# A change to a kernel

A Trainium2 kernel in raw Bass. Each change is traced through the code before it is run; then its result is given, and at the end why.

## The inputs

From the reference program:

~~~python
kernel_name = 'mk_xattn_ffn_d1_seqx_r8_b7cc3f'
~~~

The reference program's inputs, by name, type and shape:

~~~text
x: float32 [64, 64, 128]
ctx_1024: float32 [64, 64, 128]
mask_1x1xSxS2_ik0: int32 [1, 1, 64, 64]
L0_xattn_Wq: float32 [128, 128]
L0_xattn_bq: float32 [128]
L0_xattn_Wk: float32 [128, 128]
L0_xattn_bk: float32 [128]
L0_xattn_Wv: float32 [128, 128]
L0_xattn_bv: float32 [128]
L0_xattn_Wo: float32 [128, 128]
L0_xattn_bo: float32 [128]
L0_ffn_Wr: float32 [128, 8]
L0_ffn_br: float32 [8]
L0_ffn_ln_g: float32 [128]
L0_ffn_ln_b: float32 [128]
L0_ffn_W1: float32 [8, 128, 512]
L0_ffn_b1: float32 [8, 512]
L0_ffn_W2: float32 [8, 512, 128]
L0_ffn_b2: float32 [8, 128]
~~~

## The kernel

This version passes the check below. Parts that the changes do not touch are left out, as marked.

~~~python
from contextlib import ExitStack
import numpy as np
import concourse.bass as bass
from concourse import mybir
F32, BF16, I32 = mybir.dt.float32, mybir.dt.bfloat16, mybir.dt.int32
ALU = mybir.AluOpType
ACT = mybir.ActivationFunctionType
AX = mybir.AxisListType
NB, S, D, H = 64, 64, 128, 16
DK = D // H
E, F = 8, 512
T = NB * S
P = 128
NP = T // P
FC = F // P
SLOTS = (T + E * (P - 1)) // P
DUMMY = T
EPS = 1e-5
MASKED = -1e9
RW = D + 4
OW = E + D
RT = OW + 5
WP = F + FC * D + FC + D
GP = 4
NG = NP // GP
UNITS = [(GP * g, GP) for g in range(NG - 1)] + [(NP - 4, 3), (NP - 1, 1)]
NU = len(UNITS)
UR = 4
FIRST, LAST = -10, NP + 9
def wait(eng, sem, value):
    if value > 0:
        eng.wait_ge(sem, value)
def group_ops(step):
    ops = []
    for name, lead in (("k", 5), ("v", 4), ("xnT", 3), ("q", 2)):
        for g in range(NG):
            if step == (0 if (name, g) in (("k", 1), ("v", 0)) else GP * g - lead):
                ops.append((name, g))
    return ops
def unit_at(step, lag):
    return next((u for u, (first, n) in enumerate(UNITS) if first + n - 1 + lag == step), None)
def unit_of(p):
    return next(u for u, (first, n) in enumerate(UNITS) if first <= p < first + n)
def ranked_at(step):
    return next((u for u, (first, n) in enumerate(UNITS) if first + n - 1 + (9 if u < NU - 3 else 8) == step), None)
def part(u, m):
    n = UNITS[u][1]
    return range(0, min(n, 2) if n == GP else n) if m == 0 else range(2, n if n == GP else 2)
def group_at(step, lead):
    g, rest = divmod(step + lead, GP)
    return g if rest == 0 and 0 <= g < NG else None
def fill_order():
    bank = {6: [], 7: []}
    for i in range(FIRST, LAST):
        if 0 <= i - 2 < NP:
            bank[6].append(("pv", i - 2))
        bank[7] += group_ops(i)
        if 0 <= i < 3:
            bank[6].append(("weights", i))
        for name, u in (("o0", unit_at(i, 3)), ("o1", unit_at(i, 4)), ("r", ranked_at(i)), ("onT", unit_at(i, 2))):
            if u is not None and (name != "o1" or len(part(u, 1))):
                bank[6].append((name, u))
    return {key: n + 1 for b in bank for n, key in enumerate(bank[b])}
def build(nc, x, xT, ctxT, mask, wa, wb, wc, wpk, out):
    rows = nc.dram_tensor("rows_dram", [E * T + P, RW], F32).ap()
    blocks = rows[0:E * T, :].rearrange("(e j t) c -> j t e c", e=E, t=P)
    fills = fill_order()
    with ExitStack() as ctx:
        def sb(name, shape, dt=F32):
            return ctx.enter_context(nc.sbuf_tensor(name, shape, dt))
        def sem(name):
            return ctx.enter_context(nc.semaphore(name))
# ... lines 73 to 75 left out
        Wk, bk, bq, bv, bo, gcol, bcol = Wa[:, 0:D], *(Wa[:, D + n:D + n + 1] for n in range(6))
        Wq, Wv = Wb[:, 0:D], Wb[:, D:2 * D]
        Wox, Wo, Wr = Wc[:, 0:OW], Wc[:, OW:OW + D], Wc[:, OW + D:OW + D + E]
        bo_r, br_r = Wc[:, OW + D + E:2 * OW + D + E], Wc[:, 2 * OW + D + E:2 * OW + D + 2 * E]
        Wrc = sb("Wrc", [P, E])
        idle = sb("idle", [P, 512], BF16)
        bqs = sb("bqs", [P, 1])
        bo_e = sb("bo_e", [P, OW])
        ident = sb("ident", [P, P])
        eye2 = sb("eye2", [P, 2, S], BF16)
        before = sb("before", [P, P], BF16)
# ... lines 87 to 98 left out
        X = sb("X", [P, NP, D])
        XT = sb("XT", [P, T])
        C = sb("C", [P, T])
# ... lines 102 to 106 left out
        xn = sb("xn", [P, 2, GP, D])
        xnT = sb("xnT", [P, GP * P])
        QT = sb("QT", [P, 2, GP * P])
        KT = sb("KT", [P, 2, GP * P])
        Kb = sb("Kb", [P, 3, 4, P])
        VB = sb("VB", [P, 3, 2 * GP, H // 2, 2, DK + 1])
        Pr = sb("Pr", [P, 2, H * S])
        mx = sb("mx", [P, 2, H])
        PT = sb("PT", [P, 2, H * S])
        rsum = sb("rsum", [P, 2, H])
        On = sb("On", [P, 8, D])
        OT = sb("OT", [P, GP * P])
        xb = sb("xb", [P, 2, GP, OW])
# ... lines 120 to 127 left out
        lex = sb("lex", [P, 2, GP, E])
        lsum = sb("lsum", [P, 2, GP])
        cand = sb("cand", [P, 2, GP, E])
        cmx = sb("cmx", [P, 2, GP])
        oh = sb("oh", [P, 2, GP + 1, E], BF16)
        pt2 = sb("pt2", [P, 2, GP, E])
# ... lines 134 to 148 left out
        R, NW, LA, NA = 6, 3, 2, 2
        xh = sb("xh", [P, 2, P])
        WA = sb("WA", [P, E, WP])
        WR = sb("WR", [P, NW, WP])
        G = sb("G", [P, R, RW])
# ... lines 154 to 157 left out
        ps = ctx.enter_context(nc.psum_tensor("ps", [P, 8, 512], F32))
# ... lines 159 to 161 left out
        psR = ps[:, 6, 0:GP * E]
        s_wa, s_wb, s_wc, s_mask = (sem(f"w_in_{n}") for n in "abcm")
# ... lines 164 to 166 left out
        s_const, s_cdve, s_tab = sem("consts"), sem("dve_consts"), sem("table_steps")
        s_idle = sem("idle_operand")
        s_bqs, s_pen, s_wrc, s_bo = sem("bqs_ready"), sem("penalty_ready"), sem("router_weights"), sem("output_bias")
        x_in = [sem(f"x_in{g}") for g in range(NG)]
        t_in = [sem(f"xT_in{g}") for g in range(NG)]
        c_in = [sem(f"c_in{g}") for g in range(NG)]
        filled = {b: sem(f"bank{b}_filled") for b in (4, 5, 6, 7)}
        freed = {b: sem(f"bank{b}_read") for b in (4, 5, 6, 7)}
        s_st1, s_ag1, s_ve1, s_rs1, s_nm1, s_xn = (sem(n) for n in (
            "ln1_stats", "ln1_moments", "ln1_var_eps", "ln1_rstd", "ln1_shift", "xn"))
# ... lines 177 to 180 left out
        s_lgm, s_lg, s_lmx, s_lsub, s_cand, s_cmx, s_oh, s_seen, s_lex, s_ls, s_gate, s_pt2, s_pos, s_tok = (sem(n) for n in (
            "scaled_logits", "logits", "top_logit", "logits_shifted", "candidates", "first_candidate", "one_hot", "seen",
            "gate_exp", "gate_sum", "gate", "place_parts", "places", "token_ids"))
# ... lines 184 to 192 left out
        def nth(*key):
            return fills[key]
        def last_o(u):
            return nth("o1" if len(part(u, 1)) else "o0", u)
        def rows_out(u):
            return 16 * sum(UNITS[w][1] for w in range(u % UR, u + 1, UR))
        def w1_of(s, c):
            return WR[:, s % NW, P * c:P * c + P]
        def w2_of(s, c):
            return WR[:, s % NW, F + D * c:F + D * c + D]
        def b1_of(s, c):
            return WR[:, s % NW, F + FC * D + c:F + FC * D + c + 1]
        def b2_of(s):
            return WR[:, s % NW, F + FC * D + FC:WP]
        def h_ps(s, c):
            b, k = (0, c) if c < NA else (1, c - NA)
            return ps[:, 2 * (s % 2) + b, P * k:P * k + P]
        @block.sync
        def _(sp):
            def fill(j):
                wait(sp, s_fill[j % 4], 16 * (j // 4))
                sp.dma_start(blocks[j], empty[:, None, :].to_broadcast([P, E, RW])).then_inc(s_fill[j % 4], 16)
            def tokens(g):
                return slice(GP * P * g, GP * P * (g + 1))
            def load_x(g):
                sp.dma_start(X[:, GP * g:GP * g + GP, :], x[tokens(g), :].rearrange("(k t) d -> t k d", t=P)).then_inc(x_in[g], 16)
            def load_c(g):
                sp.dma_start(C[:, tokens(g)], ctxT[:, tokens(g)]).then_inc(c_in[g], 16)
            def load_t(g):
                sp.dma_start(XT[:, tokens(g)], xT[:, tokens(g)]).then_inc(t_in[g], 16)
# ... lines 223 to 257 left out
        def _(pool):
# ... lines 259 to 276 left out
            def settle(bound):
                g.reg_alu(bound, bound, (1 << 16) - 1, ALU.bitwise_and)
# ... lines 279 to 297 left out
            def scatter(u, k):
                p, r = UNITS[u][0] + k, u % UR
                pool.wait_ge(s_fill[p % 4], 16 * (p // 4 + 1))
                settle(last_row)
                g.indirect_dma_start(out=rows, out_offset=bass.IndirectOffsetOnAxis(ap=posi[:, r, k:k + 1], axis=0),
                                     in_=row[:, r, k, E:E + RW], in_offset=None, bounds_check=last_row,
                                     oob_is_err=False).then_inc(r_out[r], 16)
            for i in range(FIRST, LAST):
# ... lines 306 to 328 left out
                                    in1=bo_e[:, None, E:OW].to_broadcast([P, n, D]), op=ALU.add).then_inc(s_xb, 1)
                for u, (first, n) in enumerate(UNITS):
                    late = u >= NU - 3
                    at = i - (first + n - 1 + (9 if late else 10))
                    if at == 0:
                        pool.wait_ge(s_nm2, u + 1)
                        pool.wait_ge(s_tok, u + 1)
                        pool.wait_ge(s_gate, u + 1)
                        pool.wait_ge(s_pos, u + 1)
                    for k in range(n) if late and at == 0 else [at] if not late and 0 <= at < n else []:
                        scatter(u, k)
                if (u := unit_at(i, 5)) is not None:
                    first, n = UNITS[u]
                    pool.wait_ge(s_ve2, 2 * u + 2)
                    g.tensor_tensor(out=row[:, u % UR, 0:n, OW + 3:RT], in0=ve2[:, u % 2, 0:n, :],
# ... lines 344 to 354 left out
        def _(act):
# ... lines 356 to 359 left out
            scale = float(DK) ** -0.5
            act.wait_ge(s_wa, 16)
            a.activation(bqs[:], bq, ACT.Copy, scale=scale).then_inc(s_bqs, 1)
            for i in range(FIRST, LAST):
                if (u := unit_at(i, 3)) is not None:
                    act.wait_ge(filled[6], nth("onT", u))
                    if u >= 1:
                        act.wait_ge(filled[6], last_o(u - 1))
                    n = UNITS[u][1]
                    a.activation(OT[:, 0:P * n], ps[:, 6, 0:P * n], ACT.Copy).then_inc(freed[6], 1)
                if 0 <= i - 1 < NP:
                    p = i - 1
                    for m in range(2):
                        act.wait_ge(filled[4 + m], p + 1)
                        if m == 0 and p >= 2:
                            act.wait_ge(filled[6], nth("pv", p - 2))
                        a.activation(PT[:, p % 2, 512 * m:512 * m + 512], ps[:, 4 + m, :], ACT.Copy).then_inc(freed[4 + m], 1)
                if 0 <= i < NP:
                    act.wait_ge(s_sub, i + 1)
                    wait(act, s_pen, 3 if i == 0 else 0)
                    a.activation(Pr[:, i % 2, :], Pr[:, i % 2, :], ACT.Exp, scale=rowany[:, 0:1]).then_inc(s_p, 1)
# ... lines 381 to 391 left out
                for gr in (g for name, g in group_ops(i) if name == "v"):
                    act.wait_ge(filled[7], nth("v", gr))
                    if gr >= 3:
                        act.wait_ge(filled[6], nth("pv", GP * (gr - 2) - 1))
                    wait(act, s_cdve, 2 if gr == 0 else 0)
                    for h2 in range(2):
                        src = ps[64 * h2:64 * h2 + 64, 7, :].rearrange("k (b j d) -> k b j d", b=2 * GP, d=DK)
                        last = a.activation(VB[64 * h2:64 * h2 + 64, gr % 3, :, :, h2, 0:DK], src, ACT.Copy)
                    last.then_inc(freed[7], 1)
                for gr in (g for name, g in group_ops(i) if name == "xnT"):
                    act.wait_ge(filled[7], nth("xnT", gr))
                    if gr >= 1:
# ... lines 404 to 407 left out
                    wait(act, s_s, GP * (gr - 1))
                    wait(act, s_bqs, 1 if gr == 0 else 0)
                    a.activation(QT[:, gr % 2, :], ps[:, 7, :], ACT.Identity, bias=bqs[:, 0:1], scale=scale).then_inc(freed[7], 1)
                if (u := unit_at(i, 7)) is not None:
                    act.wait_ge(s_lsub, u + 1)
                    wait(act, s_ls, u)
                    n = UNITS[u][1]
# ... lines 415 to 417 left out
            def stage_w1(s):
                ex = act.value_load(slot[0:1, 0, s:s + 1], min_val=0, max_val=E - 1)
                wait(act, b_up, s - NW + 1)
                a.activation(WR[:, s % NW:s % NW + 1, 0:F], WA[:, bass.ds(ex, 1), 0:F], ACT.Copy).then_inc(b_w1, 1)
# ... lines 422 to 438 left out
        def _(dve):
# ... lines 440 to 446 left out
            def stats1(p):
                dve.wait_ge(x_in[p // GP], 16)
                v.bn_stats(out=st1[:, p % 4, :], in_=X[:, p, :]).then_inc(s_st1, 1)
            def moments1(p):
                dve.wait_ge(s_st1, p + 1)
                v.bn_aggr(out=mv1[:, p // GP % 2, p % GP, :], in_=st1[:, p % 4, :]).then_inc(s_ag1, 1)
            def residual(u, m):
                ks = part(u, m)
                if not ks:
                    return
                lo, hi = ks[0], ks[-1] + 1
                dve.wait_ge(filled[6], nth(f"o{m}", u))
                dve.wait_ge(s_xb, u + 1)
                wait(dve, s_bo, 2 if u == m == 0 else 0)
                if m == 0 and u >= UR:
                    dve.wait_ge(r_out[u % UR], rows_out(u - UR))
                v.tensor_tensor(out=row[:, u % UR, lo:hi, 0:OW], in0=psO[:, 0:hi - lo, :],
                                in1=xb[:, u % 2, lo:hi, :], op=ALU.add).then_inc(freed[6], 1)
            def stats2(u, m):
                for k in part(u, m):
                    dve.wait_ge(freed[6], nth(f"o{m}", u))
                    v.bn_stats(out=st2[:, k, :], in_=row[:, u % UR, k, E:OW]).then_inc(s_st2, 1)
            def moments2(u, m):
                for k in part(u, m):
                    dve.wait_ge(s_st2, UNITS[u][0] + k + 1)
                    v.bn_aggr(out=mv2[:, u % 2, k, :], in_=st2[:, k, :]).then_inc(s_ag2, 1)
            def attn_consts():
                dve.wait_ge(s_const, 9)
                v.tensor_reduce(out=hmask[:], in_=hm16[:].rearrange("p (g i) -> p i g", i=4), axis=AX.X,
                                op=ALU.max).then_inc(s_cdve, 1)
                dve.wait_ge(s_mask, 16)
                v.tensor_scalar(maskf[:], maski[:], 0, None, ALU.not_equal).then_inc(s_pen, 1)
                dve.wait_ge(s_pen, 1)
                v.tensor_reduce(out=rowany[:], in_=maskf[:], axis=AX.X, op=ALU.max).then_inc(s_pen, 1)
                v.tensor_scalar(pen[:], maskf[:, None, :].to_broadcast([P, 4, S]), -1.0, -MASKED, ALU.add, ALU.mult).then_inc(s_pen, 1)
            for i in range(FIRST, LAST):
                if i == 1:
                    dve.wait_ge(filled[6], nth("weights", 0))
                    v.tensor_tensor(out=Wrc[:], in0=Wr, in1=ps[:, 6, 0:E], op=ALU.subtract).then_inc(freed[6], 1)
                if i == 2:
                    dve.wait_ge(filled[6], nth("weights", 1))
                    v.tensor_copy(Wox[:, 0:E], ps[:, 6, 0:E]).then_inc(freed[6], 1)
                if i == 3:
                    dve.wait_ge(filled[6], nth("weights", 2))
                    v.tensor_tensor(out=bo_e[:], in0=bo_r, in1=ps[:, 6, 0:OW], op=ALU.add).then_inc(freed[6], 1)
                    dve.wait_ge(freed[6], nth("weights", 2))
                    for q in range(2):
                        v.tensor_copy(xb[:, q, :, 0:E], bo_e[:, None, 0:E].to_broadcast([P, GP, E])).then_inc(s_bo, 1)
                if (u := unit_at(i, 4)) is not None:
                    residual(u, 0)
                if (u := unit_at(i, 5)) is not None:
                    residual(u, 1)
                if (u := ranked_at(i - 1)) is not None:
                    n = UNITS[u][1]
                    dve.wait_ge(filled[6], nth("r", u))
                    v.tensor_tensor(out=pt2[:, u % 2, 0:n, :], in0=psR[:, 0:E * n].rearrange("p (k e) -> p k e", e=E), in1=oh[:, u % 2, 1:n + 1, :],
                                    op=ALU.mult).then_inc(freed[6], 1)
                if 0 <= i < NP:
                    dve.wait_ge(s_s, i + 1)
                    v.tensor_reduce(out=mx[:, i % 2, :], in_=psS.rearrange("p g (i k) -> p g i k", k=S), axis=AX.X,
# ... lines 507 to 509 left out
                    o = psPV.rearrange("p (h d) -> p h d", d=DK + 1)
                    dve.wait_ge(filled[6], nth("pv", p))
                    v.reciprocal(rsum[:, p % 2, :, None], o[:, :, DK:DK + 1]).then_inc(s_rc, 1)
                if (u := ranked_at(i - 1)) is not None:
                    n = UNITS[u][1]
                    dve.wait_ge(s_lex, u + 1)
                    v.tensor_reduce(out=lsum[:, u % 2, 0:n], in_=lex[:, u % 2, 0:n, :], axis=AX.X, op=ALU.add).then_inc(s_ls, 1)
                if 0 <= i - 2 < NP:
                    p = i - 2
                    dve.wait_ge(s_rc, p + 1)
# ... lines 520 to 527 left out
                                    in0=psS.rearrange("p g (i k) -> p g i k", k=S),
                                    in1=mx[:, i % 2, :].rearrange("p (g i) -> p g i", g=4)[:, :, :, None].to_broadcast([P, 4, 4, S]),
                                    op=ALU.subtract).then_inc(s_sub, 1)
                if (gr := group_at(i, 7)) is not None:
                    dve.wait_ge(s_rs1, gr + 1)
                    v.scalar_tensor_tensor(out=nm1[:, gr % 2, :], in0=mv1[:, gr % 2, :, 0], scalar=-1.0, in1=rs1[:, gr % 2, :],
                                           op0=ALU.mult, op1=ALU.mult).then_inc(s_nm1, 1)
                if (u := ranked_at(i - 1)) is not None:
                    n = UNITS[u][1]
                    dve.wait_ge(freed[6], nth("r", u))
                    with nc.allow_low_precision(reason="whole numbers below 2 ** 24, summed in fp32"):
                        v.tensor_reduce(out=posi[:, u % UR, 0:n], in_=pt2[:, u % 2, 0:n, :], axis=AX.X, op=ALU.add).then_inc(s_pos, 1)
                    dve.wait_ge(s_ls, u + 1)
                    v.reciprocal(row[:, u % UR, 0:n, OW + 2:OW + 3], lsum[:, u % 2, 0:n, None]).then_inc(s_gate, 1)
                if (u := unit_at(i, 6)) is not None:
                    n = UNITS[u][1]
                    dve.wait_ge(s_rs2, u + 1)
                    v.tensor_tensor(out=lgm[:, u % 2, 0:n, :], in0=row[:, u % UR, 0:n, 0:E], in1=row[:, u % UR, 0:n, OW + 4:RT].to_broadcast([P, n, E]),
# ... lines 546 to 549 left out
                    v.tensor_tensor(out=lg[:, u % 2, 0:n, :], in0=lgm[:, u % 2, 0:n, :], in1=br_r[:, None, :].to_broadcast([P, n, E]), op=ALU.add).then_inc(s_lg, 1)
                    dve.wait_ge(s_lg, u + 1)
                    v.tensor_reduce(out=lmx[:, u % 2, 0:n], in_=lg[:, u % 2, 0:n, :], axis=AX.X, op=ALU.max).then_inc(s_lmx, 1)
                if (u := unit_at(i, 7)) is not None:
                    n = UNITS[u][1]
                    dve.wait_ge(s_lmx, u + 1)
                    wait(dve, s_lex, u)
# ... lines 557 to 560 left out
                                           op0=ALU.is_equal, op1=ALU.mult).then_inc(s_cand, 1)
                    dve.wait_ge(s_cand, u + 1)
                    v.tensor_reduce(out=cmx[:, u % 2, 0:n], in_=cand[:, u % 2, 0:n, :], axis=AX.X, op=ALU.max).then_inc(s_cmx, 1)
                if (u := unit_at(i, 8)) is not None:
                    n = UNITS[u][1]
                    dve.wait_ge(s_oh, u + 1)
                    if u >= 1:
                        dve.wait_ge(filled[6], nth("r", u - 1))
                    with nc.allow_low_precision(reason="whole numbers up to 256"):
                        v.tensor_reduce(out=oh[:, (u + 1) % 2, 0, :], in_=oh[:, u % 2, 0:n + 1, :].rearrange("p k e -> p e k"),
                                        axis=AX.X, op=ALU.add).then_inc(s_seen, 1)
                if (u := unit_at(i, 4)) is not None:
                    stats2(u, 0)
                if (u := unit_at(i, 5)) is not None:
                    stats2(u, 1)
                pairs1 = [GP * gr + 2 * m + k for m in range(2) for k in range(2)
                          if (gr := group_at(i, 10 - m)) is not None]
                for p in pairs1:
                    stats1(p)
                if (u := unit_at(i, 7)) is not None:
                    n = UNITS[u][1]
                    dve.wait_ge(s_cmx, u + 1)
                    if u >= 2:
                        dve.wait_ge(filled[6], nth("r", u - 2))
                    v.tensor_tensor(out=oh[:, u % 2, 1:n + 1, :], in0=cand[:, u % 2, 0:n, :], in1=cmx[:, u % 2, 0:n, None].to_broadcast([P, n, E]),
                                    op=ALU.is_equal).then_inc(s_oh, 1)
                if (u := unit_at(i, 4)) is not None:
                    moments2(u, 0)
                if (u := unit_at(i, 5)) is not None:
                    moments2(u, 1)
                for p in pairs1:
                    moments1(p)
# ... lines 593 to 595 left out
                    v.tensor_scalar(ve1[:, gr % 2, :], mv1[:, gr % 2, :, 1], EPS, None, ALU.add).then_inc(s_ve1, 1)
                    if gr == 0:
                        attn_consts()
                if (u := unit_at(i, 5)) is not None:
                    first, n = UNITS[u]
                    dve.wait_ge(s_ag2, first + n)
                    wait(dve, s_rs2, u - 1)
# ... lines 603 to 606 left out
            def link(ins):
                k[0] += 1
                ins.then_inc(s_tab, 1)
                dve.wait_ge(s_tab, base + k[0])
# ... lines 611 to 631 left out
            def stage_w2(s):
                ex = dve.value_load(slot[0:1, 0, s:s + 1], min_val=0, max_val=E - 1)
                wait(dve, b_dn, s - NW + 1)
                wait(dve, b_ra, NA * (s - NW + 1))
                v.tensor_copy(WR[:, s % NW:s % NW + 1, F:WP], WA[:, bass.ds(ex, 1), F:WP]).then_inc(b_w2, 1)
            stage_w2(0)
            stage_w2(1)
            def norm(t):
                q = t % R
                dve.wait_ge(g_in[q], 16 * (t // R + 1))
                wait(dve, b_tx, t - 1)
                v.tensor_scalar(xh[:, t % 2, :], G[:, q, 0:D], G[:, q, D + 3:D + 4], G[:, q, D:D + 1],
                                ALU.mult, ALU.add).then_inc(b_xh, 1)
# ... lines 645 to 667 left out
        def _(pe):
            mm = nc.tensor.matmul
            def spin(n):
                for _ in range(n):
                    mm(ps[:, 0, :], idle[:, 0:P], idle[:], start=True, stop=True, skip_group_check=True)
            pe.wait_ge(s_idle, 1)
            spin(11)
            for i in range(FIRST, LAST):
                if 0 <= i < NP:
                    q, c = i // GP % 2, P * (i % GP)
# ... lines 678 to 693 left out
                if 0 <= i - 2 < NP:
                    p = i - 2
                    pe.wait_ge(freed[4], p + 1)
                    pe.wait_ge(freed[5], p + 1)
                    pe.wait_ge(freed[7], nth("v", p // GP))
                    wait(pe, freed[6], nth("pv", p) - 1)
                    for j in range(H // 2):
                        for b in range(2):
# ... lines 702 to 712 left out
                            last = nc.tensor.transpose(ps[:, 4 + m, 128 * j:128 * j + 128],
                                                       Pr[:, p % 2, 128 * (4 * m + j):128 * (4 * m + j) + 128], ident[:])
                        last.then_inc(filled[4 + m], 1)
                for gr in (g for name, g in group_ops(i) if name == "k"):
                    pe.wait_ge(c_in[gr], 16)
                    wait(pe, s_wa, 16 if gr == 0 else 0)
                    wait(pe, freed[7], nth("k", gr) - 1)
                    mm(ps[:, 7, :], Wk, C[:, GP * P * gr:GP * P * (gr + 1)], start=True, stop=True).then_inc(filled[7], 1)
                for gr in (g for name, g in group_ops(i) if name == "v"):
                    wait(pe, freed[7], nth("v", gr) - 1)
                    for b in range(2 * GP):
                        for h2 in range(2):
                            last = mm(ps[64 * h2:64 * h2 + 64, 7, 64 * b:64 * b + 64],
                                      C[:, GP * P * gr + 64 * b:GP * P * gr + 64 * b + 64],
                                      Wv.rearrange("p (j t d) -> p j t d", t=2, d=DK)[:, :, h2, :],
                                      start=True, stop=True, skip_group_check=True)
                    last.then_inc(filled[7], 1)
                for gr in (g for name, g in group_ops(i) if name == "xnT"):
                    wait(pe, s_const, 5 if gr == 0 else 0)
                    spin(9 if gr == 0 else 0)
                    pe.wait_ge(s_xn, GP * (gr + 1))
                    wait(pe, freed[7], nth("xnT", gr) - 1)
                    for k in range(GP):
                        last = nc.tensor.transpose(ps[:, 7, P * k:P * k + P], xn[:, gr % 2, k, :], ident[:])
                    last.then_inc(filled[7], 1)
                for gr in (g for name, g in group_ops(i) if name == "q"):
                    wait(pe, s_wb, 16 if gr == 0 else 0)
                    wait(pe, freed[7], nth("q", gr) - 1)
                    mm(ps[:, 7, :], Wq, xnT[:], start=True, stop=True).then_inc(filled[7], 1)
                if i == 0:
                    pe.wait_ge(s_const, 11)
                    pe.wait_ge(s_wc, 16)
                    mm(ps[:, 6, 0:E], avg[:], Wr, start=True, stop=True).then_inc(filled[6], 1)
                if i == 1:
                    pe.wait_ge(freed[6], nth("weights", 0))
                    mm(ps[:, 6, 0:E], Wo, Wrc[:], start=True, stop=True).then_inc(filled[6], 1)
                if i == 2:
                    pe.wait_ge(freed[6], nth("weights", 2) - 1)
                    mm(ps[:, 6, 0:OW], bv.to_broadcast([P, P]), Wox, start=True, stop=False, skip_group_check=True)
                    mm(ps[:, 6, 0:E], bo.to_broadcast([P, P]), Wrc[:], start=False, stop=True, skip_group_check=True).then_inc(filled[6], 1)
# ... lines 753 to 777 left out
                    for k in range(n):
                        last = nc.tensor.transpose(ps[:, 6, P * k:P * k + P], On[:, (first + k) % 8, :], ident[:])
                    last.then_inc(filled[6], 1)
            pe.wait_ge(s_seen, NU)
            mm(ps[0:1, 7, 0:E], ones[:, 0:1], oh[:, NU % 2, 0, :], start=True, stop=True).then_inc(s_tot, 1)
            pe.wait_ge(s_slot, 1)
            for s in range(-1, SLOTS + 1):
# ... lines 785 to 809 left out
_NAMES = ["x", "xT", "ctxT", "mask", "wa", "wb", "wc", "wpk"]
def kernel(**inputs):
# ... lines 812 to 816 left out
    laid = {
        "x": a["x"].reshape(T, D), "xT": a["x"].reshape(T, D).T, "ctxT": a["ctx_1024"].reshape(T, D).T,
        "mask": np.tile(a["mask_1x1xSxS2_ik0"].reshape(S, S), (2, 1)),
# ... lines 820 to 833 left out
    for n in _NAMES:
        arrays[f"in_{n}"] = np.ascontiguousarray(laid[n])
        aps.append(nc.dram_tensor(f"in_{n}", arrays[f"in_{n}"].shape, mybir.dt.from_np(arrays[f"in_{n}"].dtype),
                                  kind="ExternalInput").ap())
    out = nc.dram_tensor("out_0", (T, D), F32, kind="ExternalOutput").ap()
# ... lines 839 to 842 left out
~~~

## The check

Each version is built for the chip and then run in the instruction-level simulator with its race detector on. The run must end, and the outputs must be finite and agree with the reference within bounds. A version can fail by a data race, a semaphore race, a deadlock, NaN or inf, wrong values, a read of memory that it has not written, or a refusal by the build. The simulator fills memory that was never written with NaN and refuses most reads of bytes that still belong to an earlier tile.

## Change 1, to the kernel above

~~~diff
--- before.py
+++ after.py
@@ -26,23 +26,20 @@
 UNITS = [(GP * g, GP) for g in range(NG - 1)] + [(NP - 4, 3), (NP - 1, 1)]
 NU = len(UNITS)
 UR = 4
-FIRST, LAST = -10, NP + 9
+FIRST, LAST = -10, NP + 7
 def wait(eng, sem, value):
     if value > 0:
         eng.wait_ge(sem, value)
 def group_ops(step):
-    ops = []
-    for name, lead in (("k", 5), ("v", 4), ("xnT", 3), ("q", 2)):
-        for g in range(NG):
-            if step == (0 if (name, g) in (("k", 1), ("v", 0)) else GP * g - lead):
-                ops.append((name, g))
-    return ops
+    early = {("k", 0): -4, ("k", 1): 0, ("v", 0): None, ("v", 1): None}
+    return [(name, g) for name, lead in (("k", 5), ("v", 4), ("xnT", 3), ("q", 2)) for g in range(NG)
+            if step == early.get((name, g), GP * g - lead)]
 def unit_at(step, lag):
     return next((u for u, (first, n) in enumerate(UNITS) if first + n - 1 + lag == step), None)
 def unit_of(p):
     return next(u for u, (first, n) in enumerate(UNITS) if first <= p < first + n)
 def ranked_at(step):
-    return next((u for u, (first, n) in enumerate(UNITS) if first + n - 1 + (9 if u < NU - 3 else 8) == step), None)
+    return next((u for u, (first, n) in enumerate(UNITS) if first + n - 1 + (9 if u < NU - 3 else 7) == step), None)
 def part(u, m):
     n = UNITS[u][1]
     return range(0, min(n, 2) if n == GP else n) if m == 0 else range(2, n if n == GP else 2)
@@ -55,8 +52,10 @@
         if 0 <= i - 2 < NP:
             bank[6].append(("pv", i - 2))
         bank[7] += group_ops(i)
-        if 0 <= i < 3:
-            bank[6].append(("weights", i))
+        if 0 <= i < 2:
+            bank[6].append(("v", i))
+        if 2 <= i < 5:
+            bank[6].append(("weights", i - 2))
         for name, u in (("o0", unit_at(i, 3)), ("o1", unit_at(i, 4)), ("r", ranked_at(i)), ("onT", unit_at(i, 2))):
             if u is not None and (name != "o1" or len(part(u, 1))):
                 bank[6].append((name, u))
@@ -329,7 +328,7 @@
                                     in1=bo_e[:, None, E:OW].to_broadcast([P, n, D]), op=ALU.add).then_inc(s_xb, 1)
                 for u, (first, n) in enumerate(UNITS):
                     late = u >= NU - 3
-                    at = i - (first + n - 1 + (9 if late else 10))
+                    at = i - (first + n - 1 + (7 if late else 10))
                     if at == 0:
                         pool.wait_ge(s_nm2, u + 1)
                         pool.wait_ge(s_tok, u + 1)
@@ -337,7 +336,7 @@
                         pool.wait_ge(s_pos, u + 1)
                     for k in range(n) if late and at == 0 else [at] if not late and 0 <= at < n else []:
                         scatter(u, k)
-                if (u := unit_at(i, 5)) is not None:
+                if (u := unit_at(i, 4)) is not None:
                     first, n = UNITS[u]
                     pool.wait_ge(s_ve2, 2 * u + 2)
                     g.tensor_tensor(out=row[:, u % UR, 0:n, OW + 3:RT], in0=ve2[:, u % 2, 0:n, :],
@@ -360,13 +359,12 @@
             scale = float(DK) ** -0.5
             act.wait_ge(s_wa, 16)
             a.activation(bqs[:], bq, ACT.Copy, scale=scale).then_inc(s_bqs, 1)
+            def copy_v(gr, bank):
+                for h2 in range(2):
+                    src = ps[64 * h2:64 * h2 + 64, bank, :].rearrange("k (b j d) -> k b j d", b=2 * GP, d=DK)
+                    last = a.activation(VB[64 * h2:64 * h2 + 64, gr % 3, :, :, h2, 0:DK], src, ACT.Copy)
+                last.then_inc(freed[bank], 1)
             for i in range(FIRST, LAST):
-                if (u := unit_at(i, 3)) is not None:
-                    act.wait_ge(filled[6], nth("onT", u))
-                    if u >= 1:
-                        act.wait_ge(filled[6], last_o(u - 1))
-                    n = UNITS[u][1]
-                    a.activation(OT[:, 0:P * n], ps[:, 6, 0:P * n], ACT.Copy).then_inc(freed[6], 1)
                 if 0 <= i - 1 < NP:
                     p = i - 1
                     for m in range(2):
@@ -374,6 +372,16 @@
                         if m == 0 and p >= 2:
                             act.wait_ge(filled[6], nth("pv", p - 2))
                         a.activation(PT[:, p % 2, 512 * m:512 * m + 512], ps[:, 4 + m, :], ACT.Copy).then_inc(freed[4 + m], 1)
+                if 0 <= i < 2:
+                    act.wait_ge(filled[6], nth("v", i))
+                    wait(act, s_cdve, 2 if i == 0 else 0)
+                    copy_v(i, 6)
+                if (u := unit_at(i, 2)) is not None:
+                    act.wait_ge(filled[6], nth("onT", u))
+                    if u >= 1:
+                        act.wait_ge(filled[6], last_o(u - 1))
+                    n = UNITS[u][1]
+                    a.activation(OT[:, 0:P * n], ps[:, 6, 0:P * n], ACT.Copy).then_inc(freed[6], 1)
                 if 0 <= i < NP:
                     act.wait_ge(s_sub, i + 1)
                     wait(act, s_pen, 3 if i == 0 else 0)
@@ -393,11 +401,7 @@
                     act.wait_ge(filled[7], nth("v", gr))
                     if gr >= 3:
                         act.wait_ge(filled[6], nth("pv", GP * (gr - 2) - 1))
-                    wait(act, s_cdve, 2 if gr == 0 else 0)
-                    for h2 in range(2):
-                        src = ps[64 * h2:64 * h2 + 64, 7, :].rearrange("k (b j d) -> k b j d", b=2 * GP, d=DK)
-                        last = a.activation(VB[64 * h2:64 * h2 + 64, gr % 3, :, :, h2, 0:DK], src, ACT.Copy)
-                    last.then_inc(freed[7], 1)
+                    copy_v(gr, 7)
                 for gr in (g for name, g in group_ops(i) if name == "xnT"):
                     act.wait_ge(filled[7], nth("xnT", gr))
                     if gr >= 1:
@@ -408,7 +412,7 @@
                     wait(act, s_s, GP * (gr - 1))
                     wait(act, s_bqs, 1 if gr == 0 else 0)
                     a.activation(QT[:, gr % 2, :], ps[:, 7, :], ACT.Identity, bias=bqs[:, 0:1], scale=scale).then_inc(freed[7], 1)
-                if (u := unit_at(i, 7)) is not None:
+                if (u := unit_at(i, 6)) is not None:
                     act.wait_ge(s_lsub, u + 1)
                     wait(act, s_ls, u)
                     n = UNITS[u][1]
@@ -480,27 +484,6 @@
                 v.tensor_reduce(out=rowany[:], in_=maskf[:], axis=AX.X, op=ALU.max).then_inc(s_pen, 1)
                 v.tensor_scalar(pen[:], maskf[:, None, :].to_broadcast([P, 4, S]), -1.0, -MASKED, ALU.add, ALU.mult).then_inc(s_pen, 1)
             for i in range(FIRST, LAST):
-                if i == 1:
-                    dve.wait_ge(filled[6], nth("weights", 0))
-                    v.tensor_tensor(out=Wrc[:], in0=Wr, in1=ps[:, 6, 0:E], op=ALU.subtract).then_inc(freed[6], 1)
-                if i == 2:
-                    dve.wait_ge(filled[6], nth("weights", 1))
-                    v.tensor_copy(Wox[:, 0:E], ps[:, 6, 0:E]).then_inc(freed[6], 1)
-                if i == 3:
-                    dve.wait_ge(filled[6], nth("weights", 2))
-                    v.tensor_tensor(out=bo_e[:], in0=bo_r, in1=ps[:, 6, 0:OW], op=ALU.add).then_inc(freed[6], 1)
-                    dve.wait_ge(freed[6], nth("weights", 2))
-                    for q in range(2):
-                        v.tensor_copy(xb[:, q, :, 0:E], bo_e[:, None, 0:E].to_broadcast([P, GP, E])).then_inc(s_bo, 1)
-                if (u := unit_at(i, 4)) is not None:
-                    residual(u, 0)
-                if (u := unit_at(i, 5)) is not None:
-                    residual(u, 1)
-                if (u := ranked_at(i - 1)) is not None:
-                    n = UNITS[u][1]
-                    dve.wait_ge(filled[6], nth("r", u))
-                    v.tensor_tensor(out=pt2[:, u % 2, 0:n, :], in0=psR[:, 0:E * n].rearrange("p (k e) -> p k e", e=E), in1=oh[:, u % 2, 1:n + 1, :],
-                                    op=ALU.mult).then_inc(freed[6], 1)
                 if 0 <= i < NP:
                     dve.wait_ge(s_s, i + 1)
                     v.tensor_reduce(out=mx[:, i % 2, :], in_=psS.rearrange("p g (i k) -> p g i k", k=S), axis=AX.X,
@@ -510,10 +493,6 @@
                     o = psPV.rearrange("p (h d) -> p h d", d=DK + 1)
                     dve.wait_ge(filled[6], nth("pv", p))
                     v.reciprocal(rsum[:, p % 2, :, None], o[:, :, DK:DK + 1]).then_inc(s_rc, 1)
-                if (u := ranked_at(i - 1)) is not None:
-                    n = UNITS[u][1]
-                    dve.wait_ge(s_lex, u + 1)
-                    v.tensor_reduce(out=lsum[:, u % 2, 0:n], in_=lex[:, u % 2, 0:n, :], axis=AX.X, op=ALU.add).then_inc(s_ls, 1)
                 if 0 <= i - 2 < NP:
                     p = i - 2
                     dve.wait_ge(s_rc, p + 1)
@@ -528,18 +507,43 @@
                                     in0=psS.rearrange("p g (i k) -> p g i k", k=S),
                                     in1=mx[:, i % 2, :].rearrange("p (g i) -> p g i", g=4)[:, :, :, None].to_broadcast([P, 4, 4, S]),
                                     op=ALU.subtract).then_inc(s_sub, 1)
+                if i == 2:
+                    dve.wait_ge(filled[6], nth("weights", 0))
+                    v.tensor_tensor(out=Wrc[:], in0=Wr, in1=ps[:, 6, 0:E], op=ALU.subtract).then_inc(freed[6], 1)
+                if i == 3:
+                    dve.wait_ge(filled[6], nth("weights", 1))
+                    v.tensor_copy(Wox[:, 0:E], ps[:, 6, 0:E]).then_inc(freed[6], 1)
+                if i == 4:
+                    dve.wait_ge(filled[6], nth("weights", 2))
+                    v.tensor_tensor(out=bo_e[:], in0=bo_r, in1=ps[:, 6, 0:OW], op=ALU.add).then_inc(freed[6], 1)
+                    dve.wait_ge(freed[6], nth("weights", 2))
+                    for q in range(2):
+                        v.tensor_copy(xb[:, q, :, 0:E], bo_e[:, None, 0:E].to_broadcast([P, GP, E])).then_inc(s_bo, 1)
+                if (u := unit_at(i, 3)) is not None:
+                    residual(u, 0)
+                if (u := unit_at(i, 4)) is not None:
+                    residual(u, 1)
+                if (u := ranked_at(i)) is not None:
+                    n = UNITS[u][1]
+                    dve.wait_ge(filled[6], nth("r", u))
+                    v.tensor_tensor(out=pt2[:, u % 2, 0:n, :], in0=psR[:, 0:E * n].rearrange("p (k e) -> p k e", e=E), in1=oh[:, u % 2, 1:n + 1, :],
+                                    op=ALU.mult).then_inc(freed[6], 1)
                 if (gr := group_at(i, 7)) is not None:
                     dve.wait_ge(s_rs1, gr + 1)
                     v.scalar_tensor_tensor(out=nm1[:, gr % 2, :], in0=mv1[:, gr % 2, :, 0], scalar=-1.0, in1=rs1[:, gr % 2, :],
                                            op0=ALU.mult, op1=ALU.mult).then_inc(s_nm1, 1)
-                if (u := ranked_at(i - 1)) is not None:
+                if (u := ranked_at(i)) is not None:
+                    n = UNITS[u][1]
+                    dve.wait_ge(s_lex, u + 1)
+                    v.tensor_reduce(out=lsum[:, u % 2, 0:n], in_=lex[:, u % 2, 0:n, :], axis=AX.X, op=ALU.add).then_inc(s_ls, 1)
+                if (u := ranked_at(i)) is not None:
                     n = UNITS[u][1]
                     dve.wait_ge(freed[6], nth("r", u))
                     with nc.allow_low_precision(reason="whole numbers below 2 ** 24, summed in fp32"):
                         v.tensor_reduce(out=posi[:, u % UR, 0:n], in_=pt2[:, u % 2, 0:n, :], axis=AX.X, op=ALU.add).then_inc(s_pos, 1)
                     dve.wait_ge(s_ls, u + 1)
                     v.reciprocal(row[:, u % UR, 0:n, OW + 2:OW + 3], lsum[:, u % 2, 0:n, None]).then_inc(s_gate, 1)
-                if (u := unit_at(i, 6)) is not None:
+                if (u := unit_at(i, 5)) is not None:
                     n = UNITS[u][1]
                     dve.wait_ge(s_rs2, u + 1)
                     v.tensor_tensor(out=lgm[:, u % 2, 0:n, :], in0=row[:, u % UR, 0:n, 0:E], in1=row[:, u % UR, 0:n, OW + 4:RT].to_broadcast([P, n, E]),
@@ -550,7 +554,7 @@
                     v.tensor_tensor(out=lg[:, u % 2, 0:n, :], in0=lgm[:, u % 2, 0:n, :], in1=br_r[:, None, :].to_broadcast([P, n, E]), op=ALU.add).then_inc(s_lg, 1)
                     dve.wait_ge(s_lg, u + 1)
                     v.tensor_reduce(out=lmx[:, u % 2, 0:n], in_=lg[:, u % 2, 0:n, :], axis=AX.X, op=ALU.max).then_inc(s_lmx, 1)
-                if (u := unit_at(i, 7)) is not None:
+                if (u := unit_at(i, 6)) is not None:
                     n = UNITS[u][1]
                     dve.wait_ge(s_lmx, u + 1)
                     wait(dve, s_lex, u)
@@ -561,7 +565,7 @@
                                            op0=ALU.is_equal, op1=ALU.mult).then_inc(s_cand, 1)
                     dve.wait_ge(s_cand, u + 1)
                     v.tensor_reduce(out=cmx[:, u % 2, 0:n], in_=cand[:, u % 2, 0:n, :], axis=AX.X, op=ALU.max).then_inc(s_cmx, 1)
-                if (u := unit_at(i, 8)) is not None:
+                if (u := unit_at(i, 7)) is not None:
                     n = UNITS[u][1]
                     dve.wait_ge(s_oh, u + 1)
                     if u >= 1:
@@ -569,24 +573,24 @@
                     with nc.allow_low_precision(reason="whole numbers up to 256"):
                         v.tensor_reduce(out=oh[:, (u + 1) % 2, 0, :], in_=oh[:, u % 2, 0:n + 1, :].rearrange("p k e -> p e k"),
                                         axis=AX.X, op=ALU.add).then_inc(s_seen, 1)
+                if (u := unit_at(i, 3)) is not None:
+                    stats2(u, 0)
                 if (u := unit_at(i, 4)) is not None:
-                    stats2(u, 0)
-                if (u := unit_at(i, 5)) is not None:
                     stats2(u, 1)
                 pairs1 = [GP * gr + 2 * m + k for m in range(2) for k in range(2)
                           if (gr := group_at(i, 10 - m)) is not None]
                 for p in pairs1:
                     stats1(p)
-                if (u := unit_at(i, 7)) is not None:
+                if (u := unit_at(i, 6)) is not None:
                     n = UNITS[u][1]
                     dve.wait_ge(s_cmx, u + 1)
                     if u >= 2:
                         dve.wait_ge(filled[6], nth("r", u - 2))
                     v.tensor_tensor(out=oh[:, u % 2, 1:n + 1, :], in0=cand[:, u % 2, 0:n, :], in1=cmx[:, u % 2, 0:n, None].to_broadcast([P, n, E]),
                                     op=ALU.is_equal).then_inc(s_oh, 1)
+                if (u := unit_at(i, 3)) is not None:
+                    moments2(u, 0)
                 if (u := unit_at(i, 4)) is not None:
-                    moments2(u, 0)
-                if (u := unit_at(i, 5)) is not None:
                     moments2(u, 1)
                 for p in pairs1:
                     moments1(p)
@@ -596,7 +600,7 @@
                     v.tensor_scalar(ve1[:, gr % 2, :], mv1[:, gr % 2, :, 1], EPS, None, ALU.add).then_inc(s_ve1, 1)
                     if gr == 0:
                         attn_consts()
-                if (u := unit_at(i, 5)) is not None:
+                if (u := unit_at(i, 4)) is not None:
                     first, n = UNITS[u]
                     dve.wait_ge(s_ag2, first + n)
                     wait(dve, s_rs2, u - 1)
@@ -670,8 +674,16 @@
             def spin(n):
                 for _ in range(n):
                     mm(ps[:, 0, :], idle[:, 0:P], idle[:], start=True, stop=True, skip_group_check=True)
+            def project_v(gr, bank):
+                for b in range(2 * GP):
+                    for h2 in range(2):
+                        last = mm(ps[64 * h2:64 * h2 + 64, bank, 64 * b:64 * b + 64],
+                                  C[:, GP * P * gr + 64 * b:GP * P * gr + 64 * b + 64],
+                                  Wv.rearrange("p (j t d) -> p j t d", t=2, d=DK)[:, :, h2, :],
+                                  start=True, stop=True, skip_group_check=True)
+                last.then_inc(filled[bank], 1)
             pe.wait_ge(s_idle, 1)
-            spin(11)
+            spin(14)
             for i in range(FIRST, LAST):
                 if 0 <= i < NP:
                     q, c = i // GP % 2, P * (i % GP)
@@ -695,7 +707,7 @@
                     p = i - 2
                     pe.wait_ge(freed[4], p + 1)
                     pe.wait_ge(freed[5], p + 1)
-                    pe.wait_ge(freed[7], nth("v", p // GP))
+                    pe.wait_ge(freed[6 if p < 2 * GP else 7], nth("v", p // GP))
                     wait(pe, freed[6], nth("pv", p) - 1)
                     for j in range(H // 2):
                         for b in range(2):
@@ -713,40 +725,18 @@
                             last = nc.tensor.transpose(ps[:, 4 + m, 128 * j:128 * j + 128],
                                                        Pr[:, p % 2, 128 * (4 * m + j):128 * (4 * m + j) + 128], ident[:])
                         last.then_inc(filled[4 + m], 1)
-                for gr in (g for name, g in group_ops(i) if name == "k"):
-                    pe.wait_ge(c_in[gr], 16)
-                    wait(pe, s_wa, 16 if gr == 0 else 0)
-                    wait(pe, freed[7], nth("k", gr) - 1)
-                    mm(ps[:, 7, :], Wk, C[:, GP * P * gr:GP * P * (gr + 1)], start=True, stop=True).then_inc(filled[7], 1)
-                for gr in (g for name, g in group_ops(i) if name == "v"):
-                    wait(pe, freed[7], nth("v", gr) - 1)
-                    for b in range(2 * GP):
-                        for h2 in range(2):
-                            last = mm(ps[64 * h2:64 * h2 + 64, 7, 64 * b:64 * b + 64],
-                                      C[:, GP * P * gr + 64 * b:GP * P * gr + 64 * b + 64],
-                                      Wv.rearrange("p (j t d) -> p j t d", t=2, d=DK)[:, :, h2, :],
-                                      start=True, stop=True, skip_group_check=True)
-                    last.then_inc(filled[7], 1)
-                for gr in (g for name, g in group_ops(i) if name == "xnT"):
-                    wait(pe, s_const, 5 if gr == 0 else 0)
-                    spin(9 if gr == 0 else 0)
-                    pe.wait_ge(s_xn, GP * (gr + 1))
-                    wait(pe, freed[7], nth("xnT", gr) - 1)
-                    for k in range(GP):
-                        last = nc.tensor.transpose(ps[:, 7, P * k:P * k + P], xn[:, gr % 2, k, :], ident[:])
-                    last.then_inc(filled[7], 1)
-                for gr in (g for name, g in group_ops(i) if name == "q"):
-                    wait(pe, s_wb, 16 if gr == 0 else 0)
-                    wait(pe, freed[7], nth("q", gr) - 1)
-                    mm(ps[:, 7, :], Wq, xnT[:], start=True, stop=True).then_inc(filled[7], 1)
-                if i == 0:
+                if 0 <= i < 2:
+                    wait(pe, freed[6], nth("v", i) - 1)
+                    project_v(i, 6)
+                if i == 2:
                     pe.wait_ge(s_const, 11)
                     pe.wait_ge(s_wc, 16)
+                    pe.wait_ge(freed[6], nth("weights", 0) - 1)
                     mm(ps[:, 6, 0:E], avg[:], Wr, start=True, stop=True).then_inc(filled[6], 1)
-                if i == 1:
+                if i == 3:
                     pe.wait_ge(freed[6], nth("weights", 0))
                     mm(ps[:, 6, 0:E], Wo, Wrc[:], start=True, stop=True).then_inc(filled[6], 1)
-                if i == 2:
+                if i == 4:
                     pe.wait_ge(freed[6], nth("weights", 2) - 1)
                     mm(ps[:, 6, 0:OW], bv.to_broadcast([P, P]), Wox, start=True, stop=False, skip_group_check=True)
                     mm(ps[:, 6, 0:E], bo.to_broadcast([P, P]), Wrc[:], start=False, stop=True, skip_group_check=True).then_inc(filled[6], 1)
@@ -778,6 +768,26 @@
                     for k in range(n):
                         last = nc.tensor.transpose(ps[:, 6, P * k:P * k + P], On[:, (first + k) % 8, :], ident[:])
                     last.then_inc(filled[6], 1)
+                for gr in (g for name, g in group_ops(i) if name == "k"):
+                    pe.wait_ge(c_in[gr], 16)
+                    wait(pe, s_wa, 16 if gr == 0 else 0)
+                    wait(pe, freed[7], nth("k", gr) - 1)
+                    mm(ps[:, 7, :], Wk, C[:, GP * P * gr:GP * P * (gr + 1)], start=True, stop=True).then_inc(filled[7], 1)
+                for gr in (g for name, g in group_ops(i) if name == "v"):
+                    wait(pe, freed[7], nth("v", gr) - 1)
+                    project_v(gr, 7)
+                for gr in (g for name, g in group_ops(i) if name == "xnT"):
+                    wait(pe, s_const, 5 if gr == 0 else 0)
+                    spin(5 if gr == 0 else 0)
+                    pe.wait_ge(s_xn, GP * (gr + 1))
+                    wait(pe, freed[7], nth("xnT", gr) - 1)
+                    for k in range(GP):
+                        last = nc.tensor.transpose(ps[:, 7, P * k:P * k + P], xn[:, gr % 2, k, :], ident[:])
+                    last.then_inc(filled[7], 1)
+                for gr in (g for name, g in group_ops(i) if name == "q"):
+                    wait(pe, s_wb, 16 if gr == 0 else 0)
+                    wait(pe, freed[7], nth("q", gr) - 1)
+                    mm(ps[:, 7, :], Wq, xnT[:], start=True, stop=True).then_inc(filled[7], 1)
             pe.wait_ge(s_seen, NU)
             mm(ps[0:1, 7, 0:E], ones[:, 0:1], oh[:, NU % 2, 0, :], start=True, stop=True).then_inc(s_tot, 1)
             pe.wait_ge(s_slot, 1)
~~~

### Trace

1. Hunks in order.
 - `LAST` falls from NP + 9 = 41 to 39. `group_ops` moves ("k", 0) to step -4 and drops ("v", 0) and ("v", 1). `ranked_at` lag for u >= 6 goes from 8 to 7.
 - `fill_order`: bank 6 gains ("v", 0) and ("v", 1) at steps 0 and 1. The three weights fills move from steps 0..2 to 2..4.
 - Pool: late scatter lag 9 to 7; the `row[..., OW + 3:RT]` step lag 5 to 4.
 - ACT: `copy_v(gr, bank)`; two bank-6 copies into VB; the OT copy goes from lag 3 to lag 2 and after the PT copies; lex lag 7 to 6.
 - DVE: weights readers move to i = 2, 3, 4 and, with the residuals and pt2, after the `s_sub` op; unit lags drop by one.
 - PE: `project_v`; spins 11 to 14 and 9 to 5; pv waits on `freed[6]` for p < 8; v and weights fills of bank 6 at 0..4; bank-7 fills move to the end of the step.

2. Step range. Unit ends are 3, 7, 11, 15, 19, 23, 27, 30, 31. `ranked_at` gives 12, 16, 20, 24, 28, 32, then 34, 37, 38. The last loop step is 38, so r of unit 8 is filled, read by DVE (`ranked_at(i)`) and scattered (31 + 7 = 38). Unit 5 scatters at 33..36. Nothing is cut off by the smaller `LAST`.

3. Bank 7. New order: k0 at -4, xnT0 at -3, q0 at -2, k1 at 0, xnT1 at 1, q1 at 2, k2 at 3, v2 at 4. `step == None` is never true, so v0 and v1 leave the list. One op falls in each step, so the PE order equals the fill order. Moving the block later in the step leaves the counts alone.

4. New v fills. v0 reads C group 0, covered by `pe.wait_ge(c_in[gr], 16)` of k0 at -4. v1 at step 1 reads group 1, covered by k1 at the end of step 0. Wv is covered by the `s_wb` wait of q0 at -2. ACT keeps `wait(act, s_cdve, 2 ...)` for i = 0. pv for p = 0..3 waits for `freed[6]` >= nth("v", 0) and p = 4..7 for nth("v", 1). All bytes have a writer before their reader.

5. Bank 6 numbers, from `fill_order`. Step 0: v0 = 1. Step 1: v1 = 2. Step 2: pv0 = 3, weights0 = 4. Step 3: pv1 = 5, weights1 = 6. Step 4: pv2 = 7, weights2 = 8. Step 5: pv3 = 9, onT0 = 10. Step 6: pv4 = 11, o0 of unit 0 = 12. PE emits pv, then v, then weights, so the count of `filled[6]` agrees.

6. Does each bank-6 fill wait for the release of the one before it? v0 needs 0 and v1 needs 1, by `nth("v", i) - 1`. pv0 needs 2, by `nth("pv", p) - 1`. weights0 has a new line `pe.wait_ge(freed[6], nth("weights", 0) - 1)`, that is 3, so pv0 has been released. pv1 needs 4. weights2 needs `nth("weights", 2) - 1` = 7. That leaves weights1.

7. weights1 at i == 3: `pe.wait_ge(freed[6], nth("weights", 0))` waits for 4, but its fill number is 6 and a safe wait would need 5. Before the change weights0 = 1 and weights1 = 2 with no pv between (pv0 came at step 2), so nth("weights", 0) was exactly one less. Now pv1 = 5 sits between them. PE itself already passed `freed[6]` >= 4 for pv1, so the weights1 wait holds nothing back.

8. What could still order weights1 after DVE's reads of pv1? In step 3 PE issues scores(3), pv1, the Pr(2) transposes into banks 4 and 5, and then `mm(ps[:, 6, 0:E], Wo, Wrc[:], ...)`. Pr(2) comes from ACT's Exp at step 2, after DVE's `s_sub` of step 2. DVE reads pv1 only in its step 3: `dve.wait_ge(filled[6], nth("pv", p))` then `v.reciprocal(rsum...)` and the On product. Banks 4 and 5 are released by ACT's PT copies, which wait for `filled[4 + m]` and filled pv0, not for DVE's read of pv1. Wrc was written by DVE in step 2. No edge leads from DVE's step-3 reads to this matmul. The waits in left-out lines 702 to 712 belong to the rest of pv and to the transposes; their text is unseen.

9. Same memory or only same bank? psPV is defined in left-out lines; its waits are on `filled[6]`, and it spans H * (DK + 1) = 144 columns. weights1 writes columns 0..7 of bank 6 on all partitions. If psPV starts at column 0 the bytes overlap outright. If not, it remains a TensorE write beside a VectorE read of one bank and quadrant, which the Trainium skill's PSUM page says raises a collision and must be guarded by bank and quadrant. Either reading is an unordered conflict. `start=True` also clears written-bits of the bank, but pv1's matmuls are already issued before it in PE order.

10. Does the fault stop the run otherwise? DVE releases pv1 (5), then waits `filled[6]` >= 6, copies to Wox and reaches 6. Counts stay monotone, with one engine releasing at a time here, so no semaphore race or deadlock arises from this.

11. OT. ACT at lag 2 waits for onT(u) and `last_o(u - 1)`. At step 33: pv31, o0 of unit 7, onT of unit 8. DVE's `residual(7, 0)` at lag 3 is also step 33, and ACT waits after its PT copies. At step 32 onT of unit 7 follows r of unit 5, freed by DVE in that same step through `ranked_at(i)`. No cycle shows.

12. Router tail. Unit 8: oh at 37, seen(7) at 37, r at 38. lex(8) on ACT at 37 waits `s_ls` >= 8, given by DVE's lsum(7) at 37, which needs lex(7) from 36. DVE's shift of unit 8 comes after lsum(7). That chain makes progress. The waits in PE's r fill are in left-out lines; if they asked for seen(u) itself a cycle would follow, but nothing printed shows that.

13. Remaining DVE moves. bo_e is written at step 4 and `residual(0, 0)` runs at 6 with its `s_bo` wait. stats2 waits for `freed[6]`, moments2 for `s_st2`. These follow the lags consistently.

14. Weighing. The certain finding is in steps 7 to 9: the weights1 matmul writes bank 6 while DVE's reads of pv1 are unordered with it, because the old wait value lost its meaning when a pv fill was placed between. It is met at step 3, before outputs exist, and damage to On would come only as a consequence. The forecast is a data race.

Verdict before the run: it fails with a data race (chance of passing: 4 in 100).

### Result

The version failed with a data race.

~~~text
PsumBankConflict: PSUM bank conflict (core 0): DVE READ(ps) and the earlier PE WRITE(ps) both use PSUM bank 6, partitions 0-31, and nothing orders them: the earlier instruction is PE instruction #169 and engine DVE is only synchronized with PE instructions through #160.
Prior Instruction I-5115 :  PE Matmult wait:S[bank6_read]>=4 out=[dt.float32@ps_set+3072:[[4096, 128], [1, 8]]] in=[dt.float32@Wrc_set:[[8, 128], [1, 8]], dt.float32@Wc_set+136:[[416, 128], [1, 128]]] start_tensor_calc=True stop_tensor_calc=True tile_size=(128, 128) tile_position=(0, 0)  update:S[bank6_filled]++1
Current Instruction I-2767 : DVE Reciprocal wait:S[bank6_filled]>=5 out=[dt.float32@rsum_set+16:[[32, 128], [1, 16]]] in=[dt.float32@ps_set+3080:[[4096, 128], [9, 16]]]  update:S[row_sums]++1
~~~

## Trying a fix

Steps 7 to 9 found it. PE #169 is `weights1`, waiting for `bank6_read` >= 4; the DVE Reciprocal reads `pv1` under `bank6_filled` >= 5. Offsets 3072 and 3080 place both in bank 6. The matmul must await release 5, `nth("weights", 1) - 1`.

~~~diff
--- before.py
+++ after.py
@@ -735,5 +735,5 @@
                     mm(ps[:, 6, 0:E], avg[:], Wr, start=True, stop=True).then_inc(filled[6], 1)
                 if i == 3:
-                    pe.wait_ge(freed[6], nth("weights", 0))
+                    pe.wait_ge(freed[6], nth("weights", 1) - 1)
                     mm(ps[:, 6, 0:E], Wo, Wrc[:], start=True, stop=True).then_inc(filled[6], 1)
                 if i == 4:
~~~

The matmul now waits for 5, so DVE has finished with `pv1`, and release 4 still covers `Wrc`. DVE gives 5 before it waits for `weights1`, and PE issued the step-3 scores and `pv1` earlier, so no cycle forms. `weights0` and `weights2` already wait for 3 and 7. The remaining risk is the router tail, whose shortened lags meet waits in left-out lines that the first fault may have hidden; a pass is likely. Chance of passing: 80 in 100.

The patched version passed the check.

The pass confirms in the simulator that release 5 orders `weights1` behind DVE's reads of `pv1`; no chip was run. The patch cures the fault: PE now holds `weights1`, and what it issues behind it, until those reads are done. That DVE gives 5 with its last read of `pv1`, and before it waits for `weights1`, leans on a left-out line. No other printed fill wait of bank 6 needs mending.

## Why change 1 failed

The rule comes from the Trainium skill's PSUM page: a TensorE write and a VectorE read of one bank and quadrant must be ordered, whichever bytes they touch. Before the change weights0 = 1 and weights1 = 2 were adjacent, ahead of pv0 = 3, so the wait covered the whole bank. By that page a chip that overlaps the two would raise `PSUM_COLLISION`, mostly with wrong read data.

The trace in hindsight. The forecast was right, by the right cause. Step 7 decided it, with the numbers of step 5, and step 8 looked for another edge. Step 3 says "One op falls in each step"; step -1 has none, and the count is unharmed. Step 8 says the PT copies "wait for `filled[4 + m]` and filled pv0"; PT(1), which frees banks 4 and 5 for the Pr(2) transposes, has no pv wait, since that needs `p >= 2`. Step 11 says that at step 33 "ACT waits after its PT copies"; step 33 has none, since `i - 1` = 32 is not below NP, and the conclusion is unharmed. Steps 8, 9 and 12 leaned on left-out lines. The message settles step 9: its read offset and step put psPV at column 0 of bank 6. The patched version settles in the simulator that the chains of steps 11 and 12 hide no deadlock.

To carry over. When a fill of a shared PSUM bank is added or moves to another place in the fill order, recount every wait that guards a fill of that bank and is written as an earlier fill's number; it must come to the guarded fill's own number minus one, unless another edge already orders that fill behind the readers of the fills between.
